# A change to a kernel

A Trainium2 kernel in raw Bass. Each change is traced through the code before it is run; then its result is given, and at the end why.

## The inputs

From the reference program:

~~~python
kernel_name = 'mk_seq_preln_d1_jaxref_r4_15a2a5'
~~~

The reference program's inputs, by name, type and shape:

~~~text
L0_attn_hidden_states: float32 [4, 1024, 512]
L0_attn_Wq: float32 [512, 2048]
L0_attn_Wk: float32 [512, 2048]
L0_attn_Wv: float32 [512, 2048]
L0_attn_conv_q: float32 [2048, 4]
L0_attn_conv_k: float32 [2048, 4]
L0_attn_conv_v: float32 [2048, 4]
L0_attn_Wf1: float32 [512, 128]
L0_attn_Wf2: float32 [128, 128]
L0_attn_Wb: float32 [512, 16]
L0_attn_A_log: float32 [16]
L0_attn_dt_bias: float32 [128]
L0_attn_Wg: float32 [512, 2048]
L0_attn_bg: float32 [2048]
L0_attn_norm_w: float32 [128]
L0_attn_Wo: float32 [2048, 512]
L0_ffn_gate_W: float32 [6, 512]
L0_ffn_W1: float32 [6, 512, 352]
L0_ffn_b1: float32 [6, 352]
L0_ffn_W2: float32 [6, 352, 512]
L0_ffn_b2: float32 [6, 512]
~~~

## The kernel

This version passes the check below. Parts that the changes do not touch are left out, as marked.

~~~python
from contextlib import ExitStack
import concourse.bass as bass
from concourse import mybir
P = 128
F32 = mybir.dt.float32
F32R = mybir.dt.float32r
I32 = mybir.dt.int32
U32 = mybir.dt.uint32
ALU = mybir.AluOpType
ACT = mybir.ActivationFunctionType
# ... lines 11 to 21 stand in the diff
    def at(self, unit, k):
        return unit * self.per + k
def wait_apart(eng, sem, value, passed):
    eng.wait_ge(sem, value)
    eng.sem_inc(passed, 1)
def preln_delta_moe(nc, x, Wq, Wk, Wv, conv_q, conv_k, conv_v, Wf1, Wf2, Wb, A_log, dt_bias, Wg, bg,
                    norm_w, Wo, gate_W, W1, b1, W2, b2, out):
    B, T, D = x.shape
    H = A_log.shape[0]
# ... lines 31 to 33 left out
    KC = D // P
    J = T // P
    UC = B * P
    TAPS = conv_q.shape[1]
    HALO = TAPS - 1
    LEVELS = 7
# ... lines 40 to 47 left out
    PRODUCTS = [(2 * UC - (2 * UC >> l), UC >> l) for l in range(LEVELS + 1)]
    PC = PRODUCTS[-1][0] + PRODUCTS[-1][1]
    y_scratch = nc.dram_tensor("y_scratch", [J, B, P, H, P], F32, kind="Internal").ap()
    beta_scratch = nc.dram_tensor("beta_scratch", [H, J, UC], F32, kind="Internal").ap()
    decay_scratch = nc.dram_tensor("decay_scratch", [H, NG, J, PC], F32, kind="Internal").ap()
    with ExitStack() as whole:
        bank = [whole.enter_context(nc.psum_tensor(f"bank{i}", [P, 512], F32)) for i in range(8)]
# ... lines 55 to 61 left out
def attention(nc, ctx, env):
# ... lines 63 to 65 left out
    (B, T, D, H, NG, GG, KC, J, UC, TAPS, HALO, LEVELS, SCALE, L2_EPS, LN_EPS, GRAIN, PRODUCTS, PC) = (env[n] for n in (
        "B", "T", "D", "H", "NG", "GG", "KC", "J", "UC", "TAPS", "HALO", "LEVELS", "SCALE", "L2_EPS", "LN_EPS", "GRAIN",
        "PRODUCTS", "PC"))
    y_scratch, beta_scratch, decay_scratch = env["y_scratch"], env["beta_scratch"], env["decay_scratch"]
    bank, ident, ones, ln_eps = env["bank"], env["ident"], env["ones"], env["ln_eps"]
    def sb(name, shape, dt=F32):
        return ctx.enter_context(nc.sbuf_tensor(name, shape, dt))
# ... lines 73 to 79 left out
    pairs = sb("pairs", [P, LEVELS, UC], F32R)
    all_pairs = sb("all_pairs", [P, 2, UC])
    state = sb("state", [P, UC])
    ident_r = sb("ident_r", [P, P], F32R)
    ones_r = sb("ones_r", [P, P], F32R)
    ident_each = sb("ident_each", [P, UC])
    ZI = sb("ZI", [P, LEVELS - 1, UC], F32R)
    norm_w_col = sb("norm_w_col", [P, 1])
    l2_eps = sb("l2_eps", [P, 1])
    with ExitStack() as c0:
# ... lines 90 to 308 left out
        def _(pe):
            pe.wait_ge(pool_steps, 2)
            pe.wait_ge(consts_loaded, 16 * NCONST)
            with pe.Fori(0, J // 2) as jj:
                for p in range(2):
# ... lines 314 to 325 left out
                    for k in range(KC):
                        last = nc.tensor.matmul(bank[4][:], wf1[:, k, :], xT[:, k, bass.ds(j * UC, UC)],
                                                start=k == 0, stop=k == KC - 1)
# ... lines 329 to 331 left out
    weights = [sb(f"weights{p}", [P, 4, KC, P]) for p in range(2)]
    taps = [sb(f"taps{p}", [P, 3, TAPS]) for p in range(2)]
    bg_col = [sb(f"bg_col{p}", [P, 1]) for p in range(2)]
# ... lines 335 to 365 stand in the diff
    head_loaded = sem("head_loaded")
    unit_loaded = signal("unit_loaded", 32)
    y_stored = sem("y_stored")
# ... lines 369 to 372 left out
    diag_done = signal("diag_done", 1)
# ... lines 374 to 376 left out
    t_done = signal("t_done", LEVELS - 1)
    k_transposed = signal("k_transposed", 1)
    u_done = signal("u_done", 1)
    product_done = signal("product_done", REFINEMENTS)
    correction_done = signal("correction_done", REFINEMENTS)
    o_state_done = signal("o_state_done", 1)
    delta_done = signal("delta_done", 1)
    o_done = signal("o_done", 1)
    s_done = signal("s_done", 1)
    y_sums_done = signal("y_sums_done", 1)
    qk_halo_ready, v_halo_ready = signal("qk_halo_ready", 1), signal("v_halo_ready", 1)
    qk_conv_steps, v_conv_steps = signal("qk_conv_steps", 2 * TAPS), signal("v_conv_steps", TAPS)
    state_ready = signal("state_ready", 1)
    chunk_decay_ready = signal("chunk_decay_ready", 1)
    residual_ready = signal("residual_ready", REFINEMENTS)
    delta_refined = signal("delta_refined", REFINEMENTS)
    hats_ready = signal("hats_ready", 1)
    unit_ready = signal("unit_ready", 1)
    scaled = signal("scaled", LEVELS)
    pairs_ready = signal("pairs_ready", LEVELS + 1)
    t1_ready = signal("t1_ready", 1)
    x1_ready = signal("x1_ready", 1)
    zi_ready = signal("zi_ready", LEVELS - 1)
    yg_ready = signal("yg_ready", 1)
    y_ready = signal("y_ready", 1)
    qk_pre_ready, v_pre_ready = signal("qk_pre_ready", 2), signal("v_pre_ready", 1)
    scan_ready = signal("scan_ready", 1)
    pairs_kept = signal("pairs_kept", 1)
    silu_ready = signal("silu_ready", 2)
    squares_ready = signal("squares_ready", 2)
    v_silu_ready = signal("v_silu_ready", 1)
    sums_taken = signal("sums_taken", 2)
    rnorm_ready = signal("rnorm_ready", 2)
    y_sums_free = sem("y_sums_free")
    y_rn_ready = signal("y_rn_ready", 1)
    gate_ready = signal("gate_ready", 1)
    x_ready = signal("x_ready", LEVELS - 1)
    t_ready = signal("t_ready", LEVELS - 2)
    k_rows_ready = signal("k_rows_ready", 1)
    u_ready = signal("u_ready", 1)
    u_kept = signal("u_kept", 1)
    delta_ready = signal("delta_ready", 1)
    y_sq_ready = signal("y_sq_ready", 1)
# ... lines 420 to 422 left out
    def wait(eng, sig, unit, k):
        eng.wait_ge(sig.sem, sig.at(unit, k))
    def cols(b):
        return slice(b * P, (b + 1) * P)
    def half_cols(b):
        return slice(b * (P // 2), (b + 1) * (P // 2))
    def halves(ap, l, which):
        if len(ap.shape) == 2:
            return ap.rearrange("p (m two s) -> p m two s", two=2, s=1 << l)[:, :, which, :]
        return ap.rearrange("p k (m two s) -> p k m two s", two=2, s=1 << l)[:, :, :, which, :]
    def products(odd, l):
        at, n = PRODUCTS[l]
        return decay_u[odd][:, at:at + n]
    def by_batch(ap):
        return ap.rearrange("p (b t) -> p b t", b=B)
# ... lines 438 to 453 stand in the diff
    def _(sp):
        def load_head(h, par):
            at = bass.ds(h * P, P)
            for m, W in enumerate((Wq, Wk, Wv, Wg)):
                sp.dma_start(weights[par][:, m, :, :], W.rearrange("(k p) n -> p k n", p=P)[:, :, at]) \
                    .then_inc(head_loaded, 16)
            for m, c in enumerate((conv_q, conv_k, conv_v)):
                sp.dma_start(taps[par][:, m, :], c[at, :]).then_inc(head_loaded, 16)
# ... lines 462 to 475 left out
        for u in range(1, H * J):
            h, j = u // J, u % J
            if j == 1 and 1 <= h < H - 1:
                load_next(h, h % 2)
            wait(sp, unit_ready, u - 1, 1)
            if u >= 2:
                wait(sp, keys_scaled, u - 2, LEVELS)
                wait(sp, chunk_decay_ready, u - 2, 1)
            load_unit(h, j, u % 2)
# ... lines 485 to 491 stand in the diff
                if u is None:
                    return
                if ks[0] == 0:
                    if w == 0 and s.a_first:
                        pe.wait_ge(head_loaded, a * (16 * HEAD_LOADS // J) + 16 * HEAD_LOADS)
                    if w < 2:
                        if b is not None:
                            wait(pe, v_pre_ready if w == 0 else gate_ready, b, 1)
# ... lines 500 to 512 left out
            def diagonal():
                if m is None:
                    return
                wait(pe, unit_ready, m, 1)
                if b is not None:
                    wait(pe, k_rows_ready, b, 1)
                for i in range(B):
                    last = nc.tensor.matmul(bank[4][:, cols(i)], KR[:, cols(i)], q_hat[:, cols(i)], start=True, stop=True)
                last.then_inc(diag_done.sem, 1)
            def level(l):
                if m is None:
                    return
                if l == 0:
                    wait(pe, unit_ready, m, 1)
                else:
                    wait(pe, scaled, m, l)
                    wait(pe, keys_scaled, m, l)
                    wait(pe, pairs_ready, m, l)
                to = bank[3 + l % 2][:].rearrange("p (k b m s) -> p k b m s", k=2, b=B, s=1 << l)
                for i in range(B):
                    last = nc.tensor.matmul(to[:, :, i], KR[:, cols(i)], halves(KQ[:, :, cols(i)], l, 1),
                                            start=True, stop=True)
                last.then_inc(level_done.sem, 1)
# ... lines 536 to 545 stand in the diff
                    return
                if l == 1:
                    wait(pe, t1_ready, b, 1)
                else:
                    wait(pe, t_ready, b, l - 1)
                for i in range(B):
                    last = nc.tensor.matmul(bank[5][:, half_cols(i)], pairs[:, l, cols(i)], halves(T_inv[:, cols(i)], l, 0),
                                            start=True, stop=True)
                last.then_inc(z_done.sem, 1)
            def inverse_xt(l):
                if b is None:
                    return
                wait(pe, zi_ready, b, l)
                if l >= 2:
# ... lines 560 to 573 stand in the diff
                    return
                wait(pe, squares_rest_ready, a, which + 1)
                if which == 1:
# ... lines 577 to 639 stand in the diff
                for i in range(B):
# ... lines 641 to 694 stand in the diff
                if before is not None:
                    wait(dve, steps, before, per)
# ... lines 697 to 700 left out
            def convolve(w, which=range(TAPS)):
                u, before, par = (a, m, s.par_a) if w < 2 else (m, b, s.par_m)
                if u is None:
                    return
                steps, n = (qk_conv_steps, w * TAPS) if w < 2 else (v_conv_steps, 0)
                if 0 in which:
# ... lines 707 to 709 left out
                        wait(dve, v_pre_ready, u, 1)
                    if before is not None:
# ... lines 712 to 718 stand in the diff
                    if t == 0:
                        continue
                    wait(dve, steps, u, n + t)
                    nc.vector.scalar_tensor_tensor(conv[:, w], pre[:, w, :, t:t + P], taps[par][:, w, t:t + 1], conv[:, w],
                                                   ALU.mult, ALU.add).then_inc(steps.sem, 1)
            def scale(l):
                if m is None:
                    return
                wait(dve, level_done, m, l + 1)
                if l == 0:
                    wait(dve, unit_ready, m, 1)
                else:
                    wait(dve, scaled, m, l)
                blocks = UC >> (l + 1)
                pair = products(1 - s.odd, l).rearrange("p (m two) -> p m two", two=2)
                second_halves = halves(KQ[:], l, 1)
                nc.vector.tensor_tensor(second_halves, second_halves,
                                        pair[:, :, 0:1].unsqueeze(1).to_broadcast([P, 2, blocks, 1 << l]),
                                        ALU.mult).then_inc(scaled.sem, 1)
# ... lines 738 to 745 left out
            def keep_pairs(l):
                if m is None:
                    return
                src = bank[3 + l % 2][:].rearrange("p (k m s) -> p k m s", k=2, s=1 << l)
                mask = level_mask[:, l].rearrange("p (m s) -> p m s", s=1 << l)
                wait_apart(dve, pairs_ready.sem, pairs_ready.at(m, l + 1), dve_waits_passed)
                nc.vector.copy_predicated(halves(all_pairs[:], l, 1),
                                          mask.bitcast(I32).unsqueeze(1).to_broadcast([P, 2, UC >> (l + 1), 1 << l]), src)
# ... lines 754 to 760 stand in the diff
                                               ALU.mult).then_inc(pairs_ready.sem, 1)
            def first_inverse():
# ... lines 763 to 769 stand in the diff
                wait(dve, z_done, b, l)
# ... lines 771 to 790 stand in the diff
                wait(dve, rnorm_ready, a, 2)
                wait(dve, unit_loaded, a, 32)
                nc.vector.tensor_tensor(k_hat[:], silu[:, 1], rnorm[:, 1], ALU.mult)
                nc.vector.scalar_tensor_tensor(q_hat[:], silu[:, 0], SCALE, rnorm[:, 0], ALU.mult,
                                               ALU.mult).then_inc(hats_ready.sem, 1)
# ... lines 796 to 798 left out
                nc.vector.tensor_tensor(KR[:], k_hat[:], beta_u[:], ALU.mult)
                if m is not None:
                    wait(dve, scan_ready, m, 1)
                decay = products(s.odd, 0)
                nc.vector.scalar_tensor_tensor(KQ[:, 0], k_hat[:], -1.0, decay, ALU.mult, ALU.mult)
# ... lines 804 to 859 stand in the diff
                    return
                projected, halo_ready, ready, n = (qk_projected, qk_halo_ready, qk_pre_ready, w + 1) if w < 2 else \
                    (v_projected, v_halo_ready, v_pre_ready, 1)
                wait(act, projected, u, n)
                if w != 1:
                    wait(act, halo_ready, u, 1)
                nc.scalar.activation(pre[:, w, :, HALO:HALO + P], by_batch(bank[w % 2][:]),
                                     ACT.Copy).then_inc(ready.sem, 1)
            def silu_squares(w):
                if a is None:
# ... lines 870 to 875 stand in the diff
                wait(act, silu_ready, a, w + 1)
                nc.scalar.activation(squares[:, w], silu[:, w], ACT.Square).then_inc(squares_ready.sem, 1)
            def silu_v():
# ... lines 879 to 891 stand in the diff
                wait(act, sums_done, a, w + 1)
                if w == 0 and m is not None:
                    wait(act, unit_ready, m, 1)
                nc.scalar.activation(rnorm[:, w], bank[2][:], ACT.Ln, bias=l2_eps[:, 0:1]).then_inc(sums_taken.sem, 1)
                wait(act, sums_taken, a, w + 1)
                nc.scalar.activation(rnorm[:, w], rnorm[:, w], ACT.Exp, scale=-0.5).then_inc(rnorm_ready.sem, 1)
            def take_t(l):
# ... lines 899 to 967 stand in the diff
            if l == 0:
                wait_apart(pool, unit_ready.sem, unit_ready.at(u, 1), pool_waits_passed)
            else:
                wait_apart(pool, scaled.sem, scaled.at(u, l), pool_waits_passed)
                wait_apart(pool, keys_scaled.sem, keys_scaled.at(u, l), pool_waits_passed)
            wait_apart(pool, level_done.sem, level_done.at(u, l + 1), pool_waits_passed)
            first_halves = halves(KR[:], l, 0)
            second = products(odd, l).rearrange("p (m two) -> p m two", two=2)[:, :, 1:2]
            nc.gpsimd.tensor_tensor(first_halves, first_halves, second.to_broadcast([P, UC >> (l + 1), 1 << l]),
                                    ALU.mult).then_inc(keys_scaled.sem, 1)
        def squares_left(u, w):
            if u is None:
                return
            wait_apart(pool, silu_ready.sem, silu_ready.at(u, w + 1), pool_waits_passed)
            nc.gpsimd.tensor_tensor(conv[:, w].rearrange("p b t -> p (b t)"), silu[:, w], silu[:, w],
                                    ALU.mult).then_inc(square_ready.sem, 1)
            wait_apart(pool, square_ready.sem, square_ready.at(u, w + 1), pool_waits_passed)
# ... lines 985 to 1001 stand in the diff
        "x", "Wo", "gate_W", "W1", "b1", "W2", "b2", "out", "y_scratch", "bank", "ident", "ones", "ln_eps"))
    (B, T, D, H, KC, J, E, FF, FCH, NF, LN_EPS) = (env[n] for n in (
        "B", "T", "D", "H", "KC", "J", "E", "FF", "FCH", "NF", "LN_EPS"))
# ... lines 1005 to 1013 left out
    def sb(name, shape, dt=F32):
        return ctx.enter_context(nc.sbuf_tensor(name, shape, dt))
# ... lines 1016 to 1055 left out
    x1_ready = sem("x1_ready")
# ... lines 1057 to 1080 left out
    def _(sp):
# ... lines 1082 to 1087 left out
        def load_experts(b):
# ... lines 1089 to 1093 left out
            for n, e in enumerate(chosen):
                at = bass.ds(e, 1)
# ... lines 1096 to 1100 left out
            for n, e in enumerate(chosen):
                at = bass.ds(e, 1)
# ... lines 1103 to 1286 left out
    def _(act):
# ... lines 1288 to 1301 left out
        def gelus(b, then):
            g = 0
            for t in range(HALVES):
                for n in range(TOP):
                    for c, (f0, fn) in enumerate(FCH):
                        act.wait_ge(h_done, b * GROUPS + (g + 1))
                        nc.scalar.activation(hT[0:fn, n, c, t * 512:(t + 1) * 512], bank[4 + g % 2][0:fn, :], ACT.Gelu,
                                             bias=b1_col[0:fn, n, c:c + 1]).then_inc(h_ready, 1)
# ... lines 1310 to 1355 left out
~~~

## The check

Each version is built for the chip and then run in the instruction-level simulator with its race detector on. The run must end, and the outputs must be finite and agree with the reference within bounds. A version can fail by a data race, a semaphore race, a deadlock, NaN or inf, wrong values, a read of memory that it has not written, or a refusal by the build. The simulator fills memory that was never written with NaN and refuses most reads of bytes that still belong to an earlier tile.

## Change 1, to the kernel above

~~~diff
--- before.py
+++ after.py
@@ -11,11 +11,12 @@
 AX_X = mybir.AxisListType.X
 class Step:
     def __init__(self, par_a=None, a=None, ja=None, a_first=False, par_m=None, m=None, jm=None, m_first=False,
-                 par_b=None, b=None, h=None, j=None, ends=False, odd=None):
+                 par_b=None, b=None, c=None, h=None, j=None, ends=False, odd=None):
         self.odd = odd
         self.par_a, self.a, self.ja, self.a_first = par_a, a, ja, a_first
         self.par_m, self.m, self.jm, self.m_first = par_m, m, jm, m_first
-        self.par_b, self.b, self.h, self.j, self.ends = par_b, b, h, j, ends
+        self.par_b, self.b = par_b, b
+        self.c, self.h, self.j, self.ends = c, h, j, ends
 class Signal:
     def __init__(self, sem, per):
         self.sem, self.per = sem, per
@@ -335,31 +336,30 @@
     pre = sb("pre", [P, 3, B, HALO + P])
     conv = sb("conv", [P, 3, B, P])
     silu = sb("silu", [P, 2, UC])
-    v_u = sb("v_u", [P, UC])
-    gate = sb("gate", [P, UC])
+    v_u = conv[:, 2].rearrange("p b t -> p (b t)")
+    gate = [sb(f"gate{p}", [P, UC]) for p in range(2)]
     squares = sb("squares", [P, 2, UC], F32R)
     squares_rest = sb("squares_rest", [P, 2, UC], F32R)
     rnorm = sb("rnorm", [P, 2, UC])
     decay_u = [sb(f"decay_u{p}", [P, PC]) for p in range(2)]
     beta_u = sb("beta_u", [P, UC])
-    k_hat = sb("k_hat", [P, UC])
-    q_hat = sb("q_hat", [P, UC])
+    q_hat, k_hat = silu[:, 0], silu[:, 1]
     KQ = sb("KQ", [P, 2, UC])
     KQ_scan = sb("KQ_scan", [P, 2, UC])
     KR = sb("KR", [P, UC])
-    X = sb("X", [P, UC], F32R)
+    X = [sb(f"X{p}", [P, UC], F32R) for p in range(2)]
     T_inv = sb("T_inv", [P, UC], F32R)
-    k_rows = sb("k_rows", [P, UC])
-    pairs_scan = sb("pairs_scan", [P, 2, UC])
-    chunk_decay = sb("chunk_decay", [P, B])
+    k_rows = [sb(f"k_rows{p}", [P, UC]) for p in range(2)]
+    pairs_scan = [sb(f"pairs_scan{p}", [P, 2, UC]) for p in range(2)]
+    chunk_decay = [sb(f"chunk_decay{p}", [P, B]) for p in range(2)]
     U_sb = sb("U_sb", [P, UC])
     U_r = sb("U_r", [P, UC], F32R)
-    residual = sb("residual", [P, UC], F32R)
+    residual = U_r
     delta = sb("delta", [P, UC])
     yg = sb("yg", [P, UC])
     y_sq = sb("y_sq", [P, UC])
     y_rn = sb("y_rn", [P, UC])
-    y_out = sb("y_out", [P, UC])
+    y_out = y_rn
     HEAD_LOADS = 8
     REFINEMENTS = 2
     dve_waits_passed, pool_waits_passed = sem("dve_waits_passed"), sem("pool_waits_passed")
@@ -438,16 +438,17 @@
     def on_each_batch(ap):
         return ap.unsqueeze(1).to_broadcast([P, B, P])
     def walk(eng, step):
-        for a in range(H * J + 2):
-            f = dict(odd=a % 2)
-            if a < H * J:
-                f.update(a=a, ja=a % J, par_a=a // J % 2, a_first=a % J == 0)
-            if 0 <= a - 1 < H * J:
-                m = a - 1
-                f.update(m=m, jm=m % J, par_m=m // J % 2, m_first=m % J == 0)
-            if a >= 2:
-                b = a - 2
-                f.update(b=b, h=b // J, j=b % J, par_b=b // J % 2, ends=b % J == J - 1)
+        for n in range(H * J + 3):
+            a, m, b, c = (u if 0 <= u < H * J else None for u in (n, n - 1, n - 2, n - 3))
+            f = dict(odd=n % 2, a=a, m=m, b=b, c=c)
+            if a is not None:
+                f.update(ja=a % J, par_a=a // J % 2, a_first=a % J == 0)
+            if m is not None:
+                f.update(jm=m % J, par_m=m // J % 2, m_first=m % J == 0)
+            if b is not None:
+                f.update(par_b=b // J % 2)
+            if c is not None:
+                f.update(h=c // J, j=c % J, ends=c % J == J - 1)
             step(Step(**f))
     block = ctx.enter_context(nc.Block())
     @block.sync
@@ -485,7 +486,7 @@
     @block.tensor
     def _(pe):
         def step(s):
-            a, m, b = s.a, s.m, s.b
+            a, m, b, c = s.a, s.m, s.b, s.c
             def project(w, ks):
                 u, par, j, done = (a, s.par_a, s.ja, qk_projected) if w < 2 else \
                     (m, s.par_m, s.jm, (v_projected, gate_projected)[w - 2])
@@ -536,10 +537,11 @@
             def transpose_pairs():
                 if m is None:
                     return
-                wait(pe, pairs_ready, m, LEVELS + 1)
-                pe.wait_ge(state_ready.sem, m + 1)
+                wait(pe, pairs_ready, m, 2)
+                if b is not None:
+                    wait(pe, x_ready, b, LEVELS - 1)
                 for i in range(B):
-                    last = nc.tensor.matmul(bank[7][:, cols(i)], pairs[:, 0, cols(i)], ident_r[:], start=True, stop=True)
+                    last = nc.tensor.matmul(bank[5][:, cols(i)], pairs[:, 0, cols(i)], ident_r[:], start=True, stop=True)
                 last.then_inc(t_done.sem, 1)
             def inverse_z(l):
                 if b is None:
@@ -560,14 +562,18 @@
                     wait(pe, x_ready, b, l - 1)
                 else:
                     wait(pe, x1_ready, b, 1)
+                    if a is not None:
+                        wait(pe, sums_taken, a - 1, 2)
+                    if c is not None and c >= 1:
+                        pe.wait_ge(y_sums_free, c)
                 if l < LEVELS - 1:
                     for i in range(B):
-                        last = nc.tensor.matmul(bank[7][:, half_cols(i)], X[:, cols(i)], halves(ZI[:, l - 1, cols(i)], l, 0),
-                                                start=True, stop=True)
+                        last = nc.tensor.matmul(bank[5][:, half_cols(i)], X[b % 2][:, cols(i)],
+                                                halves(ZI[:, l - 1, cols(i)], l, 0), start=True, stop=True)
                     last.then_inc(t_done.sem, 1)
                 for i in range(B):
-                    last = nc.tensor.matmul(bank[6][:, half_cols(i)], ZI[:, l - 1, cols(i)], halves(X[:, cols(i)], l, 1),
-                                            start=True, stop=True)
+                    last = nc.tensor.matmul(bank[2][:, half_cols(i)], ZI[:, l - 1, cols(i)],
+                                            halves(X[b % 2][:, cols(i)], l, 1), start=True, stop=True)
                 last.then_inc(x_done.sem, 1)
             def sums(which):
                 if a is None:
@@ -577,63 +583,21 @@
                     wait(pe, sums_taken, a, 1)
                 elif m is not None:
                     wait(pe, sums_taken, m, 2)
-                    if b is not None:
-                        pe.wait_ge(y_sums_free, b + 1)
+                    if c is not None and c >= 1:
+                        pe.wait_ge(y_sums_free, c)
                 nc.tensor.matmul(bank[2][:], ones_r[:], squares[:, which, :], start=True, stop=False)
                 nc.tensor.matmul(bank[2][:], ones_r[:], squares_rest[:, which, :], start=False,
                                  stop=True).then_inc(sums_done.sem, 1)
-            def apply_inverse(to):
+            def apply_inverse(u, to):
                 for i in range(B):
-                    last = nc.tensor.matmul(bank[5][:, cols(i)], X[:, cols(i)], to[:, cols(i)], start=True, stop=True)
+                    last = nc.tensor.matmul(bank[7][:, cols(i)], X[u % 2][:, cols(i)], to[:, cols(i)], start=True, stop=True)
                 return last
-            def refine(n):
+            def right_side():
                 if b is None:
                     return
-                if n == 0:
-                    wait(pe, u_kept, b, 1)
-                    wait(pe, pairs_kept, b, 1)
-                    wait(pe, delta_ready, b, 1)
-                else:
-                    wait(pe, delta_refined, b, n)
-                for i in range(B):
-                    last = nc.tensor.matmul(bank[7][:, cols(i)], pairs_scan[:, 0, cols(i)], delta[:, cols(i)], start=True,
-                                            stop=True)
-                last.then_inc(product_done.sem, 1)
-            def correct_by_residual(n):
-                if b is None:
-                    return
-                wait(pe, residual_ready, b, n + 1)
-                apply_inverse(residual).then_inc(correction_done.sem, 1)
-            project(0, range(KC))
-            inverse_z(1)
-            diagonal()
-            level(0)
-            inverse_xt(1)
-            project(1, (0,))
-            inverse_z(2)
-            project(1, (1,))
-            level(1)
-            inverse_xt(2)
-            project(1, (2,))
-            inverse_z(3)
-            project(1, (3,))
-            level(2)
-            inverse_xt(3)
-            project(2, (0,))
-            inverse_z(4)
-            project(2, (1,))
-            level(3)
-            inverse_xt(4)
-            project(2, (2,))
-            inverse_z(5)
-            project(2, (3,))
-            level(4)
-            inverse_xt(5)
-            project(3, (0,))
-            inverse_z(6)
-            if b is not None:
                 wait(pe, v_silu_ready, b, 1)
                 wait(pe, scan_ready, b, 1)
+                pe.wait_ge(state_ready.sem, b + 1)
                 for i in range(B):
                     nc.tensor.matmul(bank[7][:, cols(i)], v_u[:, cols(i)], ident[:], is_transpose=True, start=i == 0,
                                      stop=False, skip_group_check=True)
@@ -641,54 +605,120 @@
                     last = nc.tensor.matmul(bank[7][:, cols(i)], KQ_scan[:, 0, cols(i)], state[:, cols(i)], start=False,
                                             stop=True, skip_group_check=True)
                 last.then_inc(u_done.sem, 1)
-            level(5)
-            inverse_xt(6)
-            project(3, (1,))
-            if b is not None:
-                wait(pe, x_ready, b, LEVELS - 1)
+            def output_of_state():
+                if b is None:
+                    return
+                if c is not None:
+                    wait(pe, yg_ready, c, 1)
                 for i in range(B):
                     last = nc.tensor.matmul(bank[6][:, cols(i)], state[:, cols(i)], KQ_scan[:, 1, cols(i)], start=i == 0,
                                             stop=False, skip_group_check=True)
                 last.then_inc(o_state_done.sem, 1)
-            if b is not None:
+            def first_delta():
+                if b is None:
+                    return
+                wait(pe, x_ready, b, LEVELS - 1)
                 wait(pe, u_ready, b, 1)
-                apply_inverse(U_r).then_inc(delta_done.sem, 1)
-            sums(0)
-            refine(0)
-            level(6)
-            correct_by_residual(0)
-            project(3, (2,))
-            refine(1)
-            sums(1)
-            correct_by_residual(1)
-            project(3, (3,))
-            if b is not None:
-                wait(pe, delta_refined, b, REFINEMENTS)
+                wait(pe, u_kept, b, 1)
+                apply_inverse(b, U_r).then_inc(delta_done.sem, 1)
+            def refine(u, n):
+                if u is None:
+                    return
+                if n == 0:
+                    wait(pe, pairs_kept, u, 1)
+                    wait(pe, delta_ready, u, 1)
+                else:
+                    wait(pe, delta_refined, u, n)
                 for i in range(B):
-                    last = nc.tensor.matmul(bank[6][:, cols(i)], delta[:, cols(i)], pairs_scan[:, 1, cols(i)], start=False,
-                                            stop=i == B - 1, skip_group_check=True)
+                    last = nc.tensor.matmul(bank[7][:, cols(i)], pairs_scan[u % 2][:, 0, cols(i)], delta[:, cols(i)],
+                                            start=True, stop=True)
+                last.then_inc(product_done.sem, 1)
+            def correct_by_residual(n):
+                if c is None:
+                    return
+                wait(pe, residual_ready, c, n + 1)
+                apply_inverse(c, residual).then_inc(correction_done.sem, 1)
+            def output_and_state():
+                if c is None:
+                    return
+                wait(pe, delta_refined, c, REFINEMENTS)
+                for i in range(B):
+                    last = nc.tensor.matmul(bank[6][:, cols(i)], delta[:, cols(i)], pairs_scan[c % 2][:, 1, cols(i)],
+                                            start=False, stop=i == B - 1, skip_group_check=True)
                 last.then_inc(o_done.sem, 1)
                 for i in range(B):
-                    last = nc.tensor.matmul(bank[7][:, cols(i)], k_rows[:, cols(i)], delta[:, cols(i)], start=True, stop=True)
+                    last = nc.tensor.matmul(bank[7][:, cols(i)], k_rows[c % 2][:, cols(i)], delta[:, cols(i)], start=True,
+                                            stop=True)
                 last.then_inc(s_done.sem, 1)
-            if m is not None:
+            def transpose_keys():
+                if m is None:
+                    return
                 wait(pe, keys_scaled, m, LEVELS)
                 wait(pe, pairs_ready, m, LEVELS)
                 for i in range(B):
                     last = nc.tensor.transpose(bank[4][:, cols(i)], KR[:, cols(i)], ident[:])
                 last.then_inc(k_transposed.sem, 1)
-            if b is not None:
+            def y_sums():
+                if c is None:
+                    return
                 if a is not None:
                     wait(pe, sums_taken, a, 2)
-                wait(pe, y_sq_ready, b, 1)
+                wait(pe, y_sq_ready, c, 1)
                 nc.tensor.matmul(bank[2][:], mean_ones[:], y_sq[:], start=True, stop=True).then_inc(y_sums_done.sem, 1)
+            correct_by_residual(0)
+            project(0, (0, 1))
+            inverse_z(1)
+            diagonal()
+            level(0)
+            inverse_xt(1)
+            refine(c, 1)
+            project(0, (2,))
+            inverse_z(2)
+            project(0, (3,))
+            level(1)
+            inverse_xt(2)
+            correct_by_residual(1)
+            project(1, (0,))
+            inverse_z(3)
+            project(1, (1,))
+            level(2)
+            inverse_xt(3)
+            project(1, (2,))
+            output_and_state()
+            inverse_z(4)
+            project(1, (3,))
+            level(3)
+            inverse_xt(4)
+            project(2, (0,))
+            inverse_z(5)
+            project(2, (1,))
+            level(4)
+            inverse_xt(5)
+            project(2, (2,))
+            inverse_z(6)
+            right_side()
+            level(5)
+            inverse_xt(6)
+            project(2, (3,))
+            output_of_state()
+            first_delta()
+            sums(0)
+            project(3, (0,))
+            level(6)
+            refine(b, 0)
+            sums(1)
+            project(3, (1,))
+            transpose_keys()
+            project(3, (2,))
             transpose_pairs()
+            y_sums()
+            project(3, (3,))
         walk(pe, step)
     @block.vector
     def _(dve):
         dve.sem_inc(state_ready.sem, 1)
         def step(s):
-            a, m, b = s.a, s.m, s.b
+            a, m, b, c = s.a, s.m, s.b, s.c
             def halo(u, first, before, steps, per, rows, ready):
                 if u is None:
                     return
@@ -712,7 +742,7 @@
                         if w < 2:
                             wait(dve, squares_rest_ready, before, w + 1)
                         else:
-                            wait(dve, v_silu_ready, before, 1)
+                            wait(dve, u_done, before, 1)
                     nc.vector.tensor_scalar(conv[:, w], pre[:, w, :, 0:P], taps[par][:, w, 0:1], None,
                                             ALU.mult).then_inc(steps.sem, 1)
                 for t in which:
@@ -754,7 +784,7 @@
                 if b is not None:
                     if l == 0:
                         wait(dve, x1_ready, b, 1)
-                        wait(dve, t1_ready, b, 1)
+                        wait(dve, t_done, b, 1)
                     else:
                         wait(dve, z_done, b, l)
                 nc.vector.scalar_tensor_tensor(halves(pairs[:, l], l, 1), src[:, 0], 1.0 / GRAIN, mask, ALU.mult,
@@ -763,7 +793,7 @@
                 if m is None:
                     return
                 wait(dve, t_done, m, 1)
-                nc.vector.tensor_tensor(T_inv[:], bank[7][:], ident_each[:], ALU.add).then_inc(t1_ready.sem, 1)
+                nc.vector.tensor_tensor(T_inv[:], bank[5][:], ident_each[:], ALU.add).then_inc(t1_ready.sem, 1)
             def add_identity_to_z(l):
                 if b is None:
                     return
@@ -771,20 +801,48 @@
                 nc.vector.tensor_tensor(halves(ZI[:, l - 1], l, 0),
                                         bank[5][:, 0:UC // 2].rearrange("p (m s) -> p m s", s=1 << l),
                                         halves(ident_each[:], l, 0), ALU.add).then_inc(zi_ready.sem, 1)
-            def take_residual(n):
-                if b is None:
-                    return
-                wait(dve, product_done, b, n + 1)
+            def take_residual(u, n):
+                if u is None:
+                    return
+                wait(dve, product_done, u, n + 1)
                 if n == 0:
-                    wait(dve, u_kept, b, 1)
+                    wait(dve, u_kept, u, 1)
                 nc.vector.tensor_tensor(residual[:], bank[7][:], U_sb[:], ALU.add).then_inc(residual_ready.sem, 1)
             def correct_delta(n):
-                if b is None:
-                    return
-                wait(dve, correction_done, b, n + 1)
+                if c is None:
+                    return
+                wait(dve, correction_done, c, n + 1)
                 if n >= 1:
-                    wait(dve, delta_refined, b, n)
-                nc.vector.tensor_tensor(delta[:], delta[:], bank[5][:], ALU.add).then_inc(delta_refined.sem, 1)
+                    wait(dve, delta_refined, c, n)
+                nc.vector.tensor_tensor(delta[:], delta[:], bank[7][:], ALU.add).then_inc(delta_refined.sem, 1)
+            def gated_output():
+                if c is None:
+                    return
+                wait(dve, o_done, c, 1)
+                wait(dve, gate_ready, c, 1)
+                nc.vector.tensor_tensor(yg[:], bank[6][:], gate[c % 2][:], ALU.mult).then_inc(yg_ready.sem, 1)
+            def next_state():
+                if c is None:
+                    return
+                wait(dve, s_done, c, 1)
+                if s.ends:
+                    nc.vector.memset(state[:], 0.0).then_inc(state_ready.sem, 1)
+                else:
+                    wait(dve, chunk_decay_ready, c, 1)
+                    for i in range(B):
+                        last = nc.vector.scalar_tensor_tensor(state[:, cols(i)], state[:, cols(i)], chunk_decay[c % 2][:, i:i + 1],
+                                                              bank[7][:, cols(i)], ALU.mult, ALU.add)
+                    last.then_inc(state_ready.sem, 1)
+            def keep_chunk_decay():
+                if m is None:
+                    return
+                nc.vector.tensor_copy(chunk_decay[m % 2][:], products(m % 2, LEVELS)).then_inc(chunk_decay_ready.sem, 1)
+            def normalised_output():
+                if c is None:
+                    return
+                wait(dve, y_rn_ready, c, 1)
+                nc.vector.scalar_tensor_tensor(y_out[:], yg[:], norm_w_col[:, 0:1], y_rn[:], ALU.mult,
+                                               ALU.mult).then_inc(y_ready.sem, 1)
             def unit_inputs():
                 if a is None:
                     return
@@ -804,56 +862,47 @@
                 nc.vector.tensor_tensor(KQ[:, 1], q_hat[:], decay, ALU.mult).then_inc(unit_ready.sem, 1)
             halo(a, s.a_first, m, qk_conv_steps, 2 * TAPS, slice(0, 2), qk_halo_ready)
             halo(m, s.m_first, b, v_conv_steps, TAPS, slice(2, 3), v_halo_ready)
+            correct_delta(0)
             add_identity_to_z(1)
             keep_diagonal()
             scale(0)
             keep_pairs(0)
-            for l in range(1, LEVELS - 1):
-                add_identity_to_z(l + 1)
-                scale(l)
-                keep_pairs(l)
-                if l >= 2:
-                    convolve(l // 2 - 1, range(l % 2 * 2, l % 2 * 2 + 2))
-            convolve(2, range(2))
-            take_residual(0)
+            take_residual(c, 1)
+            add_identity_to_z(2)
+            scale(1)
+            keep_pairs(1)
+            correct_delta(1)
+            add_identity_to_z(3)
+            scale(2)
+            keep_pairs(2)
+            convolve(0, range(2))
+            gated_output()
+            add_identity_to_z(4)
+            scale(3)
+            keep_pairs(3)
+            next_state()
+            convolve(0, range(2, TAPS))
+            add_identity_to_z(5)
+            scale(4)
+            keep_pairs(4)
+            convolve(1, range(2))
+            add_identity_to_z(6)
+            scale(5)
+            keep_pairs(5)
+            convolve(1, range(2, TAPS))
             scale(LEVELS - 1)
-            correct_delta(0)
             keep_pairs(LEVELS - 1)
-            take_residual(1)
-            correct_delta(1)
-            convolve(2, range(2, TAPS))
-            if b is not None:
-                wait(dve, o_done, b, 1)
-                wait(dve, gate_ready, b, 1)
-                nc.vector.tensor_tensor(yg[:], bank[6][:], gate[:], ALU.mult).then_inc(yg_ready.sem, 1)
-                wait(dve, s_done, b, 1)
-                if s.ends:
-                    nc.vector.memset(state[:], 0.0).then_inc(state_ready.sem, 1)
-                else:
-                    wait(dve, chunk_decay_ready, b, 1)
-                    for i in range(B):
-                        last = nc.vector.scalar_tensor_tensor(state[:, cols(i)], state[:, cols(i)], chunk_decay[:, i:i + 1],
-                                                              bank[7][:, cols(i)], ALU.mult, ALU.add)
-                    last.then_inc(state_ready.sem, 1)
-            if m is not None:
-                wait(dve, scaled, m, LEVELS)
-                if b is not None:
-                    dve.wait_ge(state_ready.sem, b + 2)
-                nc.vector.tensor_copy(chunk_decay[:], products(1 - s.odd, LEVELS)).then_inc(chunk_decay_ready.sem, 1)
+            take_residual(b, 0)
+            convolve(2)
+            keep_chunk_decay()
             unit_inputs()
             first_inverse()
-            if b is not None:
-                wait(dve, y_rn_ready, b, 1)
-                dve.wait_ge(y_stored, b * 16 + 16)
-                nc.vector.scalar_tensor_tensor(y_out[:], yg[:], norm_w_col[:, 0:1], y_rn[:], ALU.mult,
-                                               ALU.mult).then_inc(y_ready.sem, 1)
+            normalised_output()
         walk(dve, step)
     @block.scalar
     def _(act):
-        act.sem_inc(y_stored, 16)
-        act.sem_inc(y_sums_free, 1)
         def step(s):
-            a, m, b = s.a, s.m, s.b
+            a, m, b, c = s.a, s.m, s.b, s.c
             def take_projection(w):
                 u = a if w < 2 else m
                 if u is None:
@@ -870,6 +919,7 @@
                     return
                 wait(act, qk_conv_steps, a, (w + 1) * TAPS)
                 if w == 0 and m is not None:
+                    wait(act, diag_done, m, 1)
                     wait(act, unit_ready, m, 1)
                 nc.scalar.activation(silu[:, w], conv[:, w].rearrange("p b t -> p (b t)"),
                                      ACT.Silu).then_inc(silu_ready.sem, 1)
@@ -879,13 +929,13 @@
                 if b is None:
                     return
                 wait(act, v_conv_steps, b, TAPS)
-                nc.scalar.activation(v_u[:], conv[:, 2].rearrange("p b t -> p (b t)"),
+                nc.scalar.activation(v_u, conv[:, 2].rearrange("p b t -> p (b t)"),
                                      ACT.Silu).then_inc(v_silu_ready.sem, 1)
             def silu_gate():
                 if b is None:
                     return
                 wait(act, gate_projected, b, 1)
-                nc.scalar.activation(gate[:], bank[1][:], ACT.Silu, bias=bg_col[s.par_b][:, 0:1]).then_inc(gate_ready.sem, 1)
+                nc.scalar.activation(gate[b % 2][:], bank[1][:], ACT.Silu, bias=bg_col[s.par_b][:, 0:1]).then_inc(gate_ready.sem, 1)
             def inverse_norm(w):
                 if a is None:
                     return
@@ -899,69 +949,93 @@
                 if b is None:
                     return
                 wait(act, t_done, b, l + 1)
-                nc.scalar.activation(halves(T_inv[:], l, 0), bank[7][:, 0:UC // 2].rearrange("p (m s) -> p m s", s=1 << l),
+                nc.scalar.activation(halves(T_inv[:], l, 0), bank[5][:, 0:UC // 2].rearrange("p (m s) -> p m s", s=1 << l),
                                      ACT.Copy).then_inc(t_ready.sem, 1)
             def take_x(l):
                 if b is None:
                     return
                 wait(act, x_done, b, l)
-                nc.scalar.activation(halves(X[:], l, 1), bank[6][:, 0:UC // 2].rearrange("p (m s) -> p m s", s=1 << l),
+                nc.scalar.activation(halves(X[b % 2][:], l, 1), bank[2][:, 0:UC // 2].rearrange("p (m s) -> p m s", s=1 << l),
                                      ACT.Copy).then_inc(x_ready.sem, 1)
-            silu_gate()
-            take_projection(0)
-            take_t(1)
-            take_x(1)
-            silu_v()
-            take_t(2)
-            take_x(2)
-            take_projection(1)
-            take_t(3)
-            take_x(3)
-            take_t(4)
-            take_x(4)
-            silu_squares(0)
-            take_t(5)
-            take_x(5)
-            if b is not None:
+            def take_right_side():
+                if b is None:
+                    return
                 wait(act, u_done, b, 1)
                 nc.scalar.activation(U_r[:], bank[7][:], ACT.Copy).then_inc(u_ready.sem, 1)
                 nc.scalar.activation(U_sb[:], bank[7][:], ACT.Copy).then_inc(u_kept.sem, 1)
-            take_x(6)
-            take_projection(2)
-            if b is not None:
+            def take_delta():
+                if b is None:
+                    return
                 wait(act, delta_done, b, 1)
-                nc.scalar.activation(delta[:], bank[5][:], ACT.Copy).then_inc(delta_ready.sem, 1)
-            silu_squares(1)
-            nc.scalar.preload_act_table_set("natural_log_exp_and_others")
-            inverse_norm(0)
-            inverse_norm(1)
-            if m is not None:
+                nc.scalar.activation(delta[:], bank[7][:], ACT.Copy).then_inc(delta_ready.sem, 1)
+            def square_output():
+                if c is None:
+                    return
+                wait(act, yg_ready, c, 1)
+                nc.scalar.activation(y_sq[:], yg[:], ACT.Square).then_inc(y_sq_ready.sem, 1)
+            def keep_scaled():
+                if m is None:
+                    return
                 wait(act, scaled, m, LEVELS)
                 if b is not None:
                     wait(act, o_state_done, b, 1)
                 nc.scalar.activation(KQ_scan[:], KQ[:], ACT.Copy).then_inc(scan_ready.sem, 1)
-            if b is not None:
-                wait(act, yg_ready, b, 1)
-                nc.scalar.activation(y_sq[:], yg[:], ACT.Square).then_inc(y_sq_ready.sem, 1)
-            if m is not None:
+            def keep_rows():
+                if m is None:
+                    return
                 wait(act, k_transposed, m, 1)
-                if b is not None:
-                    wait(act, s_done, b, 1)
-                nc.scalar.activation(k_rows[:], bank[4][:], ACT.Copy).then_inc(k_rows_ready.sem, 1)
+                nc.scalar.activation(k_rows[m % 2][:], bank[4][:], ACT.Copy).then_inc(k_rows_ready.sem, 1)
+            def keep_all_pairs():
+                if m is None:
+                    return
                 wait(act, pairs_ready, m, LEVELS + 1)
-                if b is not None:
-                    wait(act, o_done, b, 1)
-                nc.scalar.activation(pairs_scan[:], all_pairs[:], ACT.Copy).then_inc(pairs_kept.sem, 1)
-            if b is not None:
-                wait(act, y_sums_done, b, 1)
+                nc.scalar.activation(pairs_scan[m % 2][:], all_pairs[:], ACT.Copy).then_inc(pairs_kept.sem, 1)
+            def inverse_rms():
+                if c is None:
+                    return
+                if c >= 1:
+                    act.wait_ge(y_stored, 16 * c)
+                wait(act, y_sums_done, c, 1)
                 nc.scalar.activation(y_rn[:], bank[2][:], ACT.Ln, bias=ln_eps[:, 0:1]).then_inc(y_sums_free, 1)
-                act.wait_ge(y_sums_free, b + 2)
+                act.wait_ge(y_sums_free, c + 1)
                 nc.scalar.activation(y_rn[:], y_rn[:], ACT.Exp, scale=-0.5).then_inc(y_rn_ready.sem, 1)
-                wait(act, y_ready, b, 1)
-                act.dma_start(y_scratch[bass.ds(s.j, 1), :, :, bass.ds(s.h, 1), :].rearrange("a b v h t -> v (a b h) t"),
+            def store_output():
+                if c is None:
+                    return
+                wait(act, y_ready, c, 1)
+                act.dma_start(y_scratch[s.j, :, :, s.h, :].rearrange("b v t -> v b t"),
                               by_batch(y_out[:])).then_inc(y_stored, 16)
+            silu_gate()
+            take_t(1)
+            take_x(1)
+            silu_v()
+            take_projection(0)
+            take_t(2)
+            take_x(2)
+            take_t(3)
+            take_x(3)
+            take_projection(1)
+            take_t(4)
+            take_x(4)
+            square_output()
+            silu_squares(0)
+            take_t(5)
+            take_x(5)
+            take_right_side()
+            take_x(6)
+            take_projection(2)
+            take_delta()
+            silu_squares(1)
+            keep_scaled()
+            nc.scalar.preload_act_table_set("natural_log_exp_and_others")
+            inverse_norm(0)
+            inverse_norm(1)
+            keep_rows()
+            keep_all_pairs()
+            inverse_rms()
+            store_output()
         walk(act, step)
-        act.wait_ge(y_stored, 16 * (H * J + 1))
+        act.wait_ge(y_stored, 16 * H * J)
     @block.gpsimd
     def _(pool):
         def scale_keys(u, odd, l):
@@ -985,17 +1059,23 @@
             wait_apart(pool, squares_ready.sem, squares_ready.at(u, w + 1), pool_waits_passed)
             nc.gpsimd.tensor_tensor(squares_rest[:, w], conv[:, w].rearrange("p b t -> p (b t)"), squares[:, w],
                                     ALU.subtract).then_inc(squares_rest_ready.sem, 1)
+        def first_x(u, before):
+            wait_apart(pool, pairs_ready.sem, pairs_ready.at(u, 2), pool_waits_passed)
+            if before is not None:
+                wait_apart(pool, correction_done.sem, correction_done.at(before, REFINEMENTS), pool_waits_passed)
+            nc.gpsimd.tensor_tensor(X[u % 2][:], pairs[:, 0], ident_each[:], ALU.add).then_inc(x1_ready.sem, 1)
         def step(s):
             if s.m is None:
-                squares_left(s.a, 0)
-                squares_left(s.a, 1)
+                if s.a is not None:
+                    squares_left(s.a, 0)
+                    squares_left(s.a, 1)
                 return
             for l in range(LEVELS):
                 if l >= LEVELS - 2:
                     squares_left(s.a, l - (LEVELS - 2))
                 scale_keys(s.m, 1 - s.odd, l)
-            wait_apart(pool, t_done.sem, t_done.at(s.m, 1), pool_waits_passed)
-            nc.gpsimd.tensor_tensor(X[:], pairs[:, 0], ident_each[:], ALU.add).then_inc(x1_ready.sem, 1)
+                if l == 2:
+                    first_x(s.m, s.c)
         walk(pool, step)
 def mixture(nc, ctx, env):
     (x, Wo, gate_W, W1, b1, W2, b2, out, y_scratch, bank, ident, ones, ln_eps) = (env[n] for n in (
~~~

### Trace

1. Hunks in order.
- `Step`/`walk`: fourth stage `c` = n-3; loop runs H*J+3 steps.
- Buffers: `v_u` becomes `conv[:, 2]`; `q_hat, k_hat` become `silu`; `residual` becomes `U_r`; `y_out` becomes `y_rn`; `gate`, `X`, `k_rows`, `pairs_scan`, `chunk_decay` are doubled.
- PE: transposes and T products move to bank 5, X products to bank 2, every delta product to bank 7; bank 6 holds only o. The order is rewritten.
- DVE: split into functions; waits change on `u_done`, `t_done`, `y_stored`.
- ACT: `y_stored` and `y_sums_free` lose their first increments; the `diag_done` wait is added.
- Pool: `first_x` moves after `scale_keys` l=2.

2. Space. B = 4 follows from UC = 512 filling a bank. Removed per partition: v_u 2, q/k_hat 4, residual 2, y_out 2 KiB = 10. Added: gate 2, X 2, k_rows 2, pairs_scan 4 = 10, plus 16 bytes of chunk_decay. Growth is negligible.

3. Bank 2 now has three users. n=2 (a=2, b=0): `inverse_xt(1)` waits `sums_taken` for unit 1, value 2 of its pair, so both Ln reads are over. Levels 2 to 6 each wait `x_ready` l-1. `sums(0)` follows `first_delta`, which waits `x_ready, b, LEVELS - 1`. `y_sums` waits `sums_taken, a, 2`.
 Middle step: `y_sums_free` starts at 0 and each Ln adds one; the wait for c means unit c-1's Ln. At c=0 no earlier y sum exists.

4. Does the drain lose a bank 2 wait? At n=H*J, a is None, so `inverse_xt` skips `sums_taken`; but the preceding step's `y_sums` waited for those very sums, and PE is in order. At n=H*J+2 b is None, so no PE wait on `y_sums_free` remains. `y_sums` waits `y_sq_ready`; ACT issues that Square after `act.wait_ge(y_sums_free, c + 1)` of the preceding unit. The Ln read is therefore complete.

5. Bank 5. `inverse_xt(l)` writes T after `zi_ready` l, so DVE has read Z; `inverse_z(l)` writes after `t_ready` l-1 or `t1_ready`. `transpose_pairs` waits all six `x_ready`, which lie behind `zi_ready` 6 and ACT's `take_t(5)`. `t_done` counts 1+5=6, matching `LEVELS - 1`.

6. Bank 7 in one step: `correct_by_residual(0)` after `residual_ready` 1; `refine(c, 1)` after `delta_refined` 1; correction 1 after `residual_ready` 2; the state product after `delta_refined` 2; `right_side` after `state_ready` b+1. With the initial increment, `next_state(c)` brings it to c+2 = b+1. `first_delta` waits `u_kept`, behind both ACT reads. `refine(b, 0)` waits `delta_ready`. Every overwrite has its reader's signal.

7. Bank 6 stays open from `output_of_state(b)` to the following step. No other product goes there, so no other `first_mm` clears its bits; the Trainium skill states that clear is per bank and quadrant. The next opening waits `yg_ready, c`.

8. Does the `U_r` alias lose data? `take_residual(b, 0)` waits `product_done`, issued by PE after `first_delta` consumed U_r; MATMULs complete in program order, as the Trainium skill says. `take_residual(c, 1)` follows `product_done` 2, after correction 0. The new U_r and U_sb writes wait `u_done`, and `right_side` waited for `next_state`, later on DVE than the last U_sb read.

9. The `silu` alias. ACT overwrites row 0 only after `diag_done, m` and `unit_ready, m`, covering PE and DVE readers. Row 1 follows on ACT. The in-place q/k_hat writes wait `rnorm_ready` 2, behind both sums and `squares_rest_ready`, so Pool's reads and ACT's Square are over. The lines between the hats and KR are left out.

10. The `conv[:, 2]` alias: in-place Silu, read by the `right_side` transposes. The next first tap waits `u_done, before, 1`, which replaces `v_silu_ready` and covers PE.

11. Doubled buffers. X[u%2] was last read in `correct_by_residual(1)` of u-2; `first_x` waits `correction_done` at 2 for c = u-2. `pairs_ready` 2 means diagonal plus level 0, so pairs[:, 0] is written. k_rows: `k_transposed` follows `output_and_state(c)` on PE. pairs_scan: `pairs_ready` 8 comes from DVE, which passed `o_done, c` earlier in the step. gate: `silu_gate(b)` follows ACT's preceding `yg_ready` wait. chunk_decay: DVE writes slot m%2 after `take_residual(b, 0)` waited `product_done`, which PE signals after `right_side` waited for `next_state(c)`, the reader of c's; the dropped `scaled` wait protected nothing that writes decay_u.

12. `y_rn` alias: Ln of unit c waits `y_stored` at 16*c, so all earlier stores have landed; one store is in flight, and the final wait is 16*H*J. The scalar-indexed `y_scratch` view is [P, B, P] like `by_batch(y_out)`. y_rn's DVE write precedes `y_ready`, which ACT awaited.

13. yg overwritten too early? `gated_output` waits `o_done`; PE earlier awaited the preceding `y_sq_ready`, so ACT's Square read is done. `KQ_scan` waits `o_state_done, b`.

14. Can the orders form a cycle? PE `level(0)` precedes `refine(c, 1)`; DVE `keep_pairs(0)` precedes `take_residual(c, 1)`. `output_and_state` needs `correct_delta(1)`, before DVE z 3. `right_side` needs `next_state`, before z 5, and `level(3)` is already issued.
 ACT `silu_squares(0)` needs `convolve(0)`, which needs `take_projection(0)`, earlier on ACT. `keep_scaled` needs `scale(6)`, hence `level(6)`, which PE issues before `sums(1)`; that sum needs `inverse_norm(0)` after `keep_scaled`. Pool `first_x` needs correction 1, issued before `level(2)`; `level(3)` needs only keys 0..2. Pool `squares_left(a, 1)` needs `silu_squares(1)`, after `take_delta`, fed by `first_delta` before `level(6)`. No cycle.

15. Edge trips. n=0: Pool handles only a. n=1: b None, transposes wait only `pairs_ready`. n=H*J+1 and +2: a and m are None; Pool's inner `if s.a is not None` prevents a None unit.

16. Weighing: the riskiest access is bank 2 shared by X products, norms and y sums; `sums_taken`, `y_sums_free` and the `x_ready` wait in `first_delta` close it. The left-out lines of `project`, `keep_diagonal` and the KR wait are the remaining uncertainty. No fault follows from the printed lines; a pass is forecast.

Verdict before the run: it passes the check (chance of passing: 83 in 100).

### Result

The version passed the check. It also gave the right result on a Trainium2 chip.

## Why change 1 passed

A near version was refused by the build:

~~~text
AssertionError: ran out of SBUF while allocating tensor y_rn (dt.float32[128, 512]); need 2048B, have 1888B (base=227456, top=229344)
  line 1429, in kernel: preln_delta_moe(nc, *args)
  line 60, in preln_delta_moe: attention(nc, ctx, locals())
  line 361, in attention: y_rn = sb("y_rn", [P, UC])
  line 73, in sb: return ctx.enter_context(nc.sbuf_tensor(name, shape, dt))
~~~

From that version to this one:

~~~diff
--- before.py
+++ after.py
@@ -337,5 +337,5 @@
     conv = sb("conv", [P, 3, B, P])
     silu = sb("silu", [P, 2, UC])
-    v_u = sb("v_u", [P, UC])
+    v_u = conv[:, 2].rearrange("p b t -> p (b t)")
     gate = [sb(f"gate{p}", [P, UC]) for p in range(2)]
     squares = sb("squares", [P, 2, UC], F32R)
@@ -563,4 +563,8 @@
                 else:
                     wait(pe, x1_ready, b, 1)
+                    if a is not None:
+                        wait(pe, sums_taken, a - 1, 2)
+                    if c is not None and c >= 1:
+                        pe.wait_ge(y_sums_free, c)
                 if l < LEVELS - 1:
                     for i in range(B):
@@ -569,5 +573,5 @@
                     last.then_inc(t_done.sem, 1)
                 for i in range(B):
-                    last = nc.tensor.matmul(bank[5][:, half_cols(B + i)], ZI[:, l - 1, cols(i)],
+                    last = nc.tensor.matmul(bank[2][:, half_cols(i)], ZI[:, l - 1, cols(i)],
                                             halves(X[b % 2][:, cols(i)], l, 1), start=True, stop=True)
                 last.then_inc(x_done.sem, 1)
@@ -739,5 +743,5 @@
                             wait(dve, squares_rest_ready, before, w + 1)
                         else:
-                            wait(dve, v_silu_ready, before, 1)
+                            wait(dve, u_done, before, 1)
                     nc.vector.tensor_scalar(conv[:, w], pre[:, w, :, 0:P], taps[par][:, w, 0:1], None,
                                             ALU.mult).then_inc(steps.sem, 1)
@@ -926,5 +930,5 @@
                     return
                 wait(act, v_conv_steps, b, TAPS)
-                nc.scalar.activation(v_u[:], conv[:, 2].rearrange("p b t -> p (b t)"),
+                nc.scalar.activation(v_u, conv[:, 2].rearrange("p b t -> p (b t)"),
                                      ACT.Silu).then_inc(v_silu_ready.sem, 1)
             def silu_gate():
@@ -952,5 +956,5 @@
                     return
                 wait(act, x_done, b, l)
-                nc.scalar.activation(halves(X[b % 2][:], l, 1), bank[5][:, UC // 2:].rearrange("p (m s) -> p m s", s=1 << l),
+                nc.scalar.activation(halves(X[b % 2][:], l, 1), bank[2][:, 0:UC // 2].rearrange("p (m s) -> p m s", s=1 << l),
                                      ACT.Copy).then_inc(x_ready.sem, 1)
             def take_right_side():
~~~

The tightest place is SBUF space. The near version kept `v_u = sb("v_u", [P, UC])`. The builder then stopped at `y_rn`: it needed 2048 bytes and had 1888 between base 227456 and top 229344, so it was 160 short.

The line that prevents this is `v_u = conv[:, 2].rearrange("p b t -> p (b t)")`. A `[P, 512]` fp32 tensor takes 2048 bytes per partition, so without it `y_rn` would begin at 225408 and end at 227456, leaving 1888 bytes. This counts the other allocations as equal, as the printed difference shows. After `y_rn` the printed code adds no tensor: `y_out = y_rn`. The rule comes from the message.

The alias lengthens the life of `conv[:, 2]`. Silu now writes in place, and the transposes in `right_side` read those bytes. `v_silu_ready` alone does not cover PE's read. In this DVE order `take_residual(b, 0)`, just before `convolve(2)`, already waits for `u_kept`, which ACT signals after its wait for `u_done`, so the new wait states an order that the code also has by another path (not run without it). `wait(dve, u_done, before, 1)` holds the tap until the products that include those transposes are done, and `right_side` itself waits for `v_silu_ready`. The activation now takes `v_u` as an access pattern already.

The trace in hindsight. The forecast was right. 

Step 2 decided the space: 10 KiB removed including `v_u`, 10 KiB added, plus 16 bytes of `chunk_decay`. It called the growth negligible without knowing the headroom, which the unprinted allocations hide; the message puts it at 1888 bytes, so the removal of `v_u` was essential. Step 10 closed the price of that alias with `u_done`.

Step 16 ranked the sharing of bank 2 as the riskiest access, while the near version failed on space. Steps 9 and 16 left the unprinted lines around `KR`, `project` and `keep_diagonal` open, and step 11 took the count of `keep_diagonal` from them; the simulator pass settles those doubts for the simulator, and the chip run gave the right result.

To carry over. When buffers are doubled and others aliased to pay for them, add the bytes with and without each alias, and check that the overwrite of the shared bytes waits for the alias's last reader rather than for its writer.
